# A change to a kernel

A Trainium2 kernel in Tile for eight cores. Each change is traced through the code before it is run; then its result is given, and at the end why.

## The inputs

From the reference program:

~~~python
kernel_name = 'mk_adaln_d2_jaxref_r8_fe2360'
~~~

The reference program's inputs, by name, type and shape, before any split over the cores:

~~~text
L0_attn_x: bfloat16 [8, 512, 128]
L0_attn_w_qkv: bfloat16 [384, 128]
L0_attn_w_proj: bfloat16 [128, 128]
L0_attn_b_proj: bfloat16 [128]
L0_ffn_gamma: bfloat16 [128]
L0_ffn_beta: bfloat16 [128]
L0_ffn_Wg: bfloat16 [8, 128]
L0_ffn_W1: bfloat16 [8, 128, 512]
L0_ffn_b1: bfloat16 [8, 512]
L0_ffn_W2: bfloat16 [8, 512, 128]
L0_ffn_b2: bfloat16 [8, 128]
L0_c: bfloat16 [8, 128]
L0_wmod: bfloat16 [128, 768]
L1_attn_Wq: bfloat16 [128, 128]
L1_attn_bq: bfloat16 [128]
L1_attn_Wk: bfloat16 [128, 128]
L1_attn_bk: bfloat16 [128]
L1_attn_Wv: bfloat16 [128, 1024]
L1_attn_bv: bfloat16 [1024]
L1_attn_gamma: bfloat16 [128]
L1_attn_beta: bfloat16 [128]
L1_ffn_gate_w: bfloat16 [8, 128]
L1_ffn_expert_w: bfloat16 [8, 128, 128]
L1_c: bfloat16 [8, 128]
L1_wmod: bfloat16 [128, 768]
~~~

## The kernel

This version passes the check below.

~~~python
import contextlib
import concourse.tile as tile
from concourse import mybir
import concourse.bass as bass
F32 = mybir.dt.float32
BF = mybir.dt.bfloat16
U32 = mybir.dt.uint32
I32 = mybir.dt.int32
A = mybir.AluOpType
AF = mybir.ActivationFunctionType
ET = mybir.EngineType
X = mybir.AxisListType.X
R8 = ("core_a", "core_b", "hbm")
PIECES = ((0, 1), (2,), (3,))
BOUND = 40.0
def input_shard_spec():
    return {
        "L0_attn_x": (R8, None, None),
        "L0_c": (R8, None),
        "L1_c": (R8, None),
    }
def kernel(tc, ins, outs):
    nc = tc.nc
    V, S, G, T, Y = nc.vector, nc.scalar, nc.gpsimd, nc.tensor, nc.sync
    with contextlib.ExitStack() as st:
        sp = st.enter_context(tc.sbuf_pool(name="sb", bufs=1))
        hp = st.enter_context(tc.sbuf_pool(name="hid", bufs=6))
        tp = st.enter_context(tc.sbuf_pool(name="tail", bufs=3))
        prp = st.enter_context(tc.sbuf_pool(name="pr", bufs=2))
        pp = st.enter_context(tc.psum_pool(name="ps", bufs=1))
        def sb(shape, dt, name):
            return sp.tile(shape, dt, name=name)
        def psb(dt=F32):
            return pp.tile([128, 512], dt, name="b1", tag="b1", bufs=2)
        def psy(shape=(128, 512), dt=F32):
            return pp.tile(list(shape), dt, name="y1", tag="y", bufs=2)
        def psu(shape=(128, 1024), dt=F32):
            return pp.tile(list(shape), dt, name="u1", tag="up", bufs=2)
        ms = st.enter_context(contextlib.ExitStack())
        ms.enter_context(tc.manual_schedule(engines={ET.PE, ET.DVE, ET.Activation, ET.Pool}))
        xt = sb([128, 4, 128], BF, "xt")
        cc_ = sb([128, 2], BF, "cc_")
        wmod = sb([128, 2, 768], BF, "wmod")
        wqkv = sb([128, 3, 128], BF, "wqkv")
        wpr = sb([128, 128], BF, "wpr")
        W1 = sb([128, 8, 512], BF, "W1")
        W2 = sb([128, 8, 4, 128], BF, "W2")
        rows = sb([8, 2, 128], BF, "rows")
        b1r = sb([128, 4096], BF, "b1r")
        b2r = sb([8, 128], BF, "b2r")
        colb = sb([128, 6], BF, "colb")
        bqv = sb([128, 1152], BF, "bqv")
        wq = sb([128, 2, 128], BF, "wq")
        wv = sb([128, 1024], BF, "wv")
        ew = sb([128, 8, 128], BF, "ew")
        def col(i, n):
            Y.dma_start(out=colb[:, i:i + 1], in_=ins[n].rearrange("(d a) -> d a", a=1))
        V.memset(b1r[:], 0.0)
        V.memset(bqv[:], 0.0)
        S.dma_start(out=xt[:], in_=ins["L0_attn_x"][0].rearrange("(c p) d -> p c d", p=128))
        Y.dma_start(out=cc_[:, 0:1], in_=ins["L0_c"].rearrange("a d -> d a"))
        Y.dma_start(out=wmod[:, 0, :], in_=ins["L0_wmod"][:, :])
        col(0, "L0_ffn_gamma")
        col(1, "L0_ffn_beta")
        S.dma_start(out=wqkv[:], in_=ins["L0_attn_w_qkv"].rearrange("(j p) d -> p j d", p=128))
        Y.dma_start(out=cc_[:, 1:2], in_=ins["L1_c"].rearrange("a d -> d a"))
        Y.dma_start(out=wmod[:, 1, :], in_=ins["L1_wmod"][:, :])
        S.dma_start(out=wpr[:], in_=ins["L0_attn_w_proj"][:, :])
        col(4, "L0_attn_b_proj")
        S.dma_start(out=W1[:, 0:4], in_=ins["L0_ffn_W1"][0:4].rearrange("e d f -> d e f"))
        Y.dma_start(out=b1r[0:1, :], in_=ins["L0_ffn_b1"].rearrange("(a e) f -> a (e f)", a=1))
        col(2, "L1_attn_gamma")
        col(3, "L1_attn_beta")
        Y.dma_start(out=W1[:, 4:8], in_=ins["L0_ffn_W1"][4:8].rearrange("e d f -> d e f"))
        Y.dma_start(out=rows[:, 0, :], in_=ins["L0_ffn_Wg"][:, :])
        Y.dma_start(out=wq[:, 0, :], in_=ins["L1_attn_Wq"][:, :])
        Y.dma_start(out=wq[:, 1, :], in_=ins["L1_attn_Wk"][:, :])
        Y.dma_start(out=bqv[0:1, 0:128], in_=ins["L1_attn_bq"].rearrange("(a d) -> a d", a=1))
        Y.dma_start(out=bqv[0:1, 128:1152], in_=ins["L1_attn_bv"].rearrange("(a d) -> a d", a=1))
        Y.dma_start(out=W2[:, 0:4], in_=ins["L0_ffn_W2"][0:4].rearrange("e (k p) d -> p e k d", p=128))
        Y.dma_start(out=wv[:], in_=ins["L1_attn_Wv"][:, :])
        Y.dma_start(out=b2r[:], in_=ins["L0_ffn_b2"][:, :])
        Y.dma_start(out=W2[:, 4:8], in_=ins["L0_ffn_W2"][4:8].rearrange("e (k p) d -> p e k d", p=128))
        Y.dma_start(out=ew[:], in_=ins["L1_ffn_expert_w"].rearrange("e f h -> f e h"))
        Y.dma_start(out=rows[:, 1, :], in_=ins["L1_ffn_gate_w"][:, :])
        S.preload_act_table_set("natural_log_exp_and_others")
        ident = sb([128, 128], BF, "ident")
        mask = sb([128, 128], BF, "mask")
        e127 = sb([128, 1], F32, "e127")
        eps = sb([128, 2], F32, "eps")
        mhalf = sb([128, 2], F32, "mhalf")
        mone = sb([128, 1], F32, "mone")
        L127 = sb([128, 128], BF, "L127")
        onesb = sb([128, 128], BF, "onesb")
        rowc = sb([128, 1], F32, "rowc")
        iota8 = sb([128, 8], U32, "iota8")
        hsel = sb([128, 2, 8], BF, "hsel")
        n0 = sb([128, 4, 128], BF, "n0")
        n1 = sb([128, 4, 128], BF, "n1")
        va = sb([128, 4, 129], BF, "va")
        vp = sb([128, 4, 8, 17], BF, "vp")
        wqp = sb([128, 2, 8, 32], BF, "wqp")
        ind = sb([128, 34], BF, "ind")
        x3n = [sb([128, 128], BF, "x3n%d" % c) for c in range(4)]
        V.memset(ident[:], 0.0)
        V.memset(mask[:], 1.0)
        V.memset(e127[:], 0.0)
        V.memset(eps[:, 0:1], 1e-5)
        V.memset(eps[:, 1:2], 1e-6)
        V.memset(mhalf[:], -0.5)
        V.memset(mone[:], -1.0)
        V.memset(L127[:], 0.0)
        V.memset(L127[:, 127:128], 1.0)
        V.memset(onesb[:], 1.0)
        V.memset(rowc[:], 0.0)
        V.memset(hsel[:], 1.0)
        V.memset(n0[:, :, 127:128], 1.0)
        V.memset(n1[:, :, 127:128], 1.0)
        V.memset(va[:, :, 128:129], 1.0)
        V.memset(vp[:, :, :, 16:17], 1.0)
        V.memset(wqp[:], 0.0)
        V.memset(ind[:], 0.0)
        for c in range(4):
            V.memset(x3n[c][:, 127:128], 1.0)
        def pool_consts():
            G.iota(iota8[:], pattern=[[1, 8]], base=0, channel_multiplier=0)
            mk3 = mask[:].rearrange("p (b e) -> p b e", e=8)
            G.affine_select(out=mk3, in_=mk3, pattern=[[-8, 16], [0, 8]], compare_op=A.is_ge, fill=0.0, base=0, channel_multiplier=1)
            G.affine_select(out=mk3, in_=mk3, pattern=[[8, 16], [0, 8]], compare_op=A.is_ge, fill=0.0, base=7, channel_multiplier=-1)
            G.affine_select(out=hsel[:], in_=hsel[:], pattern=[[128, 2], [-32, 8]], compare_op=A.is_ge, fill=0.0, base=0, channel_multiplier=1)
            G.affine_select(out=hsel[:], in_=hsel[:], pattern=[[-128, 2], [32, 8]], compare_op=A.is_ge, fill=0.0, base=15, channel_multiplier=-1)
            for j in range(4):
                G.affine_select(out=rowc[:], in_=rowc[:], pattern=[[0, 1]], compare_op=A.not_equal, fill=1.0, base=-32 * j - 16, channel_multiplier=1)
            G.affine_select(out=wqp[:, 1, :, 16:17], in_=wqp[:, 1, :, 16:17], pattern=[[0, 8], [0, 1]], compare_op=A.not_equal, fill=1.0, base=-127, channel_multiplier=1)
        G.affine_select(out=ident[:], in_=ident[:], pattern=[[-1, 128]], compare_op=A.not_equal, fill=1.0, base=0, channel_multiplier=1)
        G.affine_select(out=e127[:], in_=e127[:], pattern=[[0, 1]], compare_op=A.not_equal, fill=1.0, base=-127, channel_multiplier=1)
        silh = sb([128, 2, 2], BF, "silh")
        mod = [sb([128, 6], F32, "mod%d" % l) for l in range(2)]
        modp = [sb([128, 2], F32, "modp%d" % l) for l in range(2)]
        gg = [sb([128, 2], F32, "gg%d" % l) for l in range(2)]
        rb = [sb([128, 3, 128], F32, "rb%d" % l) for l in range(2)]
        ENG = (V, G)
        sc = [sb([128, 2], F32, "sc%d" % l) for l in range(2)]
        def mod_exp(l):
            ENG[l].tensor_scalar(out=sc[l][:, 0:1], in0=cc_[:, l:l + 1], scalar1=-80.0, scalar2=None, op0=A.max)
            S.activation(out=sc[l][:, 1:2], in_=sc[l][:, 0:1], func=AF.Exp, scale=-1.0)
        def mod_silu(l):
            E = ENG[l]
            sd = sb([128, 2], F32, "sd%d" % l)
            E.tensor_scalar(out=sd[:, 0:1], in0=sc[l][:, 1:2], scalar1=1.0, scalar2=None, op0=A.add)
            sil = sb([128, 1], F32, "sil%d" % l)
            if l == 0:
                V.reciprocal(out=sd[:, 1:2], in_=sd[:, 0:1])
            else:
                G.tensor_tensor(out=sd[:, 1:2], in0=sd[:, 0:1], in1=mone[:], op=A.pow)
            E.tensor_tensor(out=sil[:], in0=sd[:, 1:2], in1=cc_[:, l:l + 1], op=A.mult)
            E.tensor_copy(out=silh[:, l, 0:1], in_=sil[:])
            E.tensor_tensor(out=silh[:, l, 1:2], in0=sil[:], in1=silh[:, l, 0:1], op=A.subtract)
        def mod_mm(l):
            mp = pp.tile([128, 6, 2], F32, name="y1", tag="y", bufs=2)
            for j in range(6):
                T.matmul(mp[:, j, :], lhsT=wmod[:, l, j * 128:(j + 1) * 128], rhs=silh[:, l, :], start=True, stop=True)
            return mp
        def mod_sum(l, mp):
            if l == 0:
                V.tensor_reduce(out=mod[l][:], in_=mp[:], axis=X, op=A.add)
            else:
                mps = sb([128, 6, 2], F32, "mps")
                S.copy(out=mps[:], in_=mp[:])
                G.tensor_tensor(out=mod[l][:], in0=mps[:, :, 0], in1=mps[:, :, 1], op=A.add)
            ENG[l].tensor_scalar(out=modp[l][:], in0=mod[l][:, 1::3], scalar1=1.0, scalar2=None, op0=A.add)
        mb = [sb([128, 2, 3], BF, "mb%d" % l) for l in range(2)]
        def mod_gates(l):
            for _ in mod_gates_(l):
                pass
        def mod_gates_(l):
            E = ENG[l]
            sg = sb([128, 2], F32, "sg%d" % l)
            E.tensor_scalar(out=sg[:], in0=mod[l][:, 2::3], scalar1=0.0, scalar2=2.0, op0=A.is_ge, op1=A.mult)
            cols = sb([128, 3], F32, "cols%d" % l)
            E.tensor_copy(out=cols[:, 0:1], in_=modp[l][:, 1 - l:2 - l])
            E.tensor_scalar(out=sg[:], in0=sg[:], scalar1=-1.0, scalar2=None, op0=A.add)
            if l == 0:
                yield
            mg = sb([128, 2], F32, "mg%d" % l)
            c0 = 4 - 3 * l
            E.tensor_copy(out=cols[:, 1:2], in_=mod[l][:, c0 - 1:c0])
            E.tensor_tensor(out=mg[:], in0=sg[:], in1=mod[l][:, 2::3], op=A.mult)
            E.tensor_scalar(out=mg[:], in0=mg[:], scalar1=0.25, scalar2=None, op0=A.max)
            E.tensor_tensor(out=gg[l][:], in0=sg[:], in1=mg[:], op=A.mult)
            E.tensor_copy(out=cols[:, 2:3], in_=gg[l][:, 1 - l:2 - l])
            E.tensor_copy(out=mb[l][:, 0, :], in_=cols[:])
            E.tensor_tensor(out=mb[l][:, 1, :], in0=cols[:], in1=mb[l][:, 0, :], op=A.subtract)
        def mod_rows(l):
            pr = psb()
            for i in range(3):
                for k in range(2):
                    T.matmul(pr[:, i * 128:(i + 1) * 128], lhsT=mb[l][:, k, i:i + 1].to_broadcast([128, 128]), rhs=ident[:], start=(k == 0), stop=(k == 1))
            return pr
        def rows_out(l, pr):
            S.copy(out=rb[l][:].rearrange("p a b -> p (a b)"), in_=pr[:, 0:384])
        def fold_matrix(i, nm, E):
            gc = sb([128, 2], F32, nm + "g")
            E.tensor_copy(out=gc[:, 0:1], in_=colb[:, i:i + 1])
            E.tensor_tensor(out=gc[:, 1:2], in0=gc[:, 0:1], in1=e127[:], op=A.mult)
            m = sb([128, 128], BF, nm)
            E.tensor_scalar(out=m[:], in0=ident[:], scalar1=gc[:, 0:1], scalar2=gc[:, 1:2], op0=A.mult, op1=A.subtract)
            E.tensor_copy(out=m[:, 127:128], in_=colb[:, i + 1:i + 2])
            return m
        def bn(src, cs, nm):
            s6 = sb([128, len(cs), 6], F32, nm + "s")
            for i, c in enumerate(cs):
                V.bn_stats(out=s6[:, i, :], in_=src(c))
            return s6
        def aggr(s6, nm):
            mv = sb([128, s6.shape[1], 2], F32, nm + "m")
            for i in range(s6.shape[1]):
                V.bn_aggr(out=mv[:, i, :], in_=s6[:, i, :])
            return mv
        def rstd(mv, n, nm, pool=False):
            r = sb([128, n], F32, nm + "r")
            v = sb([128, n], F32, nm + "v")
            if pool:
                V.tensor_scalar(out=v[:], in0=mv[:, :, 1], scalar1=1e-5, scalar2=None, op0=A.add)
                G.tensor_tensor(out=r[:], in0=v[:], in1=mhalf[:, 0:n], op=A.pow)
            else:
                S.activation(out=v[:], in_=mv[:, :, 1], func=AF.Ln, bias=eps[:, 0:1])
                S.activation(out=r[:], in_=v[:], func=AF.Exp, scale=-0.5)
            return r
        class adaln:
            def __init__(self, xv, l, cs, nm, h, n, pool):
                self.xv, self.l, self.cs, self.nm, self.h, self.n, self.pool = xv, l, cs, nm, h, n, pool
            def bn1(self):
                self.s = bn(self.xv, self.cs, self.nm + "a")
            def r1(self):
                self.mv = aggr(self.s, self.nm + "a")
                self.r = rstd(self.mv, len(self.cs), self.nm + "a", self.pool)
            def t1(self):
                self.t = sb([128, len(self.cs), 128], F32, self.nm + "t")
                for i, c in enumerate(self.cs):
                    V.scalar_tensor_tensor(out=self.t[:, i, :], in0=self.xv(c), scalar=self.mv[:, i, 0:1], in1=rb[self.l][:, 0, :], op0=A.subtract, op1=A.mult)
            def h1(self):
                for i, c in enumerate(self.cs):
                    V.scalar_tensor_tensor(out=self.h[:, c, :], in0=self.t[:, i, :], scalar=self.r[:, i:i + 1], in1=rb[self.l][:, 1, :], op0=A.mult, op1=A.add)
            def bn2(self):
                self.s2 = bn(lambda c: self.h[:, c, :], self.cs, self.nm + "b")
            def r2(self):
                self.mv2 = aggr(self.s2, self.nm + "b")
                self.rr = rstd(self.mv2, len(self.cs), self.nm + "b", self.pool)
            def n1(self):
                for i, c in enumerate(self.cs):
                    V.tensor_scalar(out=self.n[:, c, 0:127], in0=self.h[:, c, 0:127], scalar1=self.mv2[:, i, 0:1], scalar2=self.rr[:, i:i + 1], op0=A.subtract, op1=A.mult)
            def s1(self):
                self.bn1()
                self.r1()
                self.t1()
            def s2_(self):
                self.h1()
                self.bn2()
                self.r2()
        def toT(src, cs):
            p = psb(BF)
            for i, c in enumerate(cs):
                T.transpose(out=p[:, i * 128:(i + 1) * 128], in_=src[:, c, :], identity=ident[:])
            return p
        def toT_out(dst, p, cs):
            V.tensor_copy(out=dst[:, cs[0] * 128:(cs[-1] + 1) * 128], in_=p[:, 0:128 * len(cs)])
        ALL = range(4)
        M0 = fold_matrix(0, "M0", G)
        pool_consts()
        W1f = sb([128, 8, 512], BF, "W1f")
        def fold_half(e, i, p):
            if i == 0:
                T.matmul(p[:], lhsT=M0[:], rhs=W1[:, e, :], start=True, stop=False)
            else:
                T.matmul(p[:], lhsT=L127[:], rhs=b1r[:, e * 512:(e + 1) * 512], start=False, stop=True)
        def fold_W1(e):
            p = psy()
            for i in range(2):
                fold_half(e, i, p)
            return p
        def fold_out(e, p):
            S.copy(out=W1f[:, e, :], in_=p[:])
        def fold(e):
            fold_out(e, fold_W1(e))
        mod_exp(0)
        s6 = bn(lambda c: xt[:, c, :], ALL, "l0")
        mv = aggr(s6, "l0")
        r = rstd(mv, 4, "l0")
        mod_silu(0)
        wT = sb([128, 3, 128], BF, "wT")
        pw = psb(BF)
        for j in (1, 0, 2):
            T.transpose(out=pw[:, j * 128:(j + 1) * 128], in_=wqkv[:, j, :], identity=ident[:])
        S.copy(out=wT[:].rearrange("p a b -> p (a b)"), in_=pw[:, 0:384])
        mp0 = mod_mm(0)
        xh = sb([128, 4, 128], BF, "xh")
        hT = sb([128, 512], BF, "hT")
        pt = psb(BF)
        def hT_out(hf):
            V.tensor_scalar(out=hT[:, hf * 256:hf * 256 + 256], in0=pt[:, hf * 256:hf * 256 + 256], scalar1=modp[0][:, 0:1], scalar2=mod[0][:, 0:1], op0=A.mult, op1=A.add)
        g0 = mod_gates_(0)
        for c in ALL:
            V.tensor_scalar(out=xh[:, c, :], in0=xt[:, c, :], scalar1=mv[:, c, 0:1], scalar2=r[:, c:c + 1], op0=A.subtract, op1=A.mult)
            T.transpose(out=pt[:, c * 128:(c + 1) * 128], in_=xh[:, c, :], identity=ident[:])
            if c == 1:
                mod_sum(0, mp0)
                p0 = psy()
                fold_half(0, 0, p0)
        fold_half(0, 1, p0)
        next(g0)
        hT_out(0)
        hT_out(1)
        mod_exp(1)
        mod_silu(1)
        pk = psu((128, 512))
        pq = psu((128, 512))
        pv = psb()
        ke = sb([128, 2, 512], BF, "ke")
        km = sb([128, 2, 512], BF, "km")
        kf = sb([128, 512], BF, "kf")
        qf = sb([128, 512], BF, "qf")
        for c in ALL:
            T.matmul(pk[:, c * 128:(c + 1) * 128], lhsT=hT[:, c * 128:(c + 1) * 128], rhs=wT[:, 1, :], start=True, stop=True)
        S.activation(out=ke[:, 0, :], in_=pk[:], func=AF.Exp)
        T.matmul(pq[:], lhsT=wT[:, 0, :], rhs=hT[:], start=True, stop=True)
        S.activation(out=ke[:, 1, :], in_=pq[:], func=AF.Exp)
        for c in ALL:
            T.matmul(pv[:, c * 128:(c + 1) * 128], lhsT=hT[:, c * 128:(c + 1) * 128], rhs=wT[:, 2, :], start=True, stop=True)
        for _ in g0:
            pass
        def elu(i, ps, dst):
            V.tensor_scalar(out=km[:, i, :], in0=ke[:, i, :], scalar1=1.0, scalar2=None, op0=A.min)
            V.scalar_tensor_tensor(out=dst[:], in0=ps[:], scalar=0.0, in1=km[:, i, :], op0=A.max, op1=A.add)
        elu(0, pk, kf)
        S.copy(out=va[:, :, 0:128], in_=pv[:].rearrange("p (c d) -> p c d", c=4))
        fold_out(0, p0)
        elu(1, pq, qf)
        pkv = psb()
        for c in ALL:
            T.matmul(pkv[:, 0:129], lhsT=kf[:, c * 128:(c + 1) * 128], rhs=va[:, c, :], start=(c == 0), stop=(c == 3))
        mp1 = mod_mm(1)
        mod_sum(1, mp1)
        p1 = fold_W1(1)
        fold_out(1, p1)
        kvs = sb([128, 2, 128], BF, "kvs")
        ks = sb([128, 1], F32, "ks")
        V.tensor_copy(out=ks[:], in_=pkv[:, 128:129])
        V.tensor_scalar(out=kvs[:, 1, :], in0=mask[:], scalar1=ks[:], scalar2=None, op0=A.mult)
        V.tensor_tensor(out=kvs[:, 0, :], in0=pkv[:, 0:128], in1=mask[:], op=A.mult)
        pden = psu((128, 512))
        pnum = psu((128, 2, 512))
        T.matmul(pden[:], lhsT=kvs[:, 1, :], rhs=qf[:], start=True, stop=True)
        T.matmul(pnum[:, 0, 0:256], lhsT=kvs[:, 0, :], rhs=qf[:, 0:256], start=True, stop=True)
        wps = sb([128, 128], BF, "wps")
        V.tensor_scalar(out=wps[:], in0=wpr[:], scalar1=gg[0][:, 0:1], scalar2=None, op0=A.mult)
        bpc = sb([128, 1], F32, "bpc")
        V.tensor_tensor(out=bpc[:], in0=gg[0][:, 0:1], in1=colb[:, 4:5], op=A.mult)
        pwp = psb(BF)
        T.transpose(out=pwp[:, 0:128], in_=wps[:], identity=ident[:])
        T.matmul(pnum[:, 1, 0:256], lhsT=kvs[:, 0, :], rhs=qf[:, 256:512], start=True, stop=True)
        pr0 = mod_rows(0)
        bpd = sb([128, 128], BF, "bpd")
        V.tensor_scalar(out=bpd[:], in0=ident[:], scalar1=bpc[:], scalar2=None, op0=A.mult)
        wpT = sb([128, 128], BF, "wpT")
        V.tensor_copy(out=wpT[:], in_=pwp[:, 0:128])
        z1 = sb([128, 512], F32, "z1")
        zh = [sb([128, 256], F32, "zh%d" % i) for i in range(2)]
        oT = [sb([128, 256], BF, "oT%d" % i) for i in range(2)]
        x1 = sb([128, 4, 128], F32, "x1")
        def divide(hf):
            sl = slice(hf * 256, hf * 256 + 256)
            S.activation(out=z1[:, sl], in_=pden[:, sl], func=AF.Ln, bias=eps[:, 1:2])
            S.activation(out=zh[hf][:], in_=z1[:, sl], func=AF.Exp, scale=-1.0)
        def divided(hf):
            V.tensor_tensor(out=oT[hf][:], in0=pnum[:, hf, 0:256], in1=zh[hf][:], op=A.mult)
        px = [None, None]
        def proj(hf):
            px[hf] = psb()
            for i in range(2):
                T.matmul(px[hf][:, i * 128:(i + 1) * 128], lhsT=onesb[:], rhs=bpd[:], start=(i == 0), stop=False, skip_group_check=True)
            for i in range(2):
                T.matmul(px[hf][:, i * 128:(i + 1) * 128], lhsT=oT[hf][:, i * 128:(i + 1) * 128], rhs=wpT[:], start=False, stop=(i == 1), skip_group_check=True)
        def proj_out(hf):
            V.tensor_tensor(out=x1[:, 2 * hf:2 * hf + 2, :], in0=px[hf][:, 0:256].rearrange("p (c d) -> p c d", c=2), in1=xt[:, 2 * hf:2 * hf + 2, :], op=A.add)
        divide(0)
        divided(0)
        divide(1)
        proj(0)
        p2 = fold_W1(2)
        rows_out(0, pr0)
        fold_out(2, p2)
        proj_out(0)
        mod_gates(1)
        M1 = fold_matrix(2, "M1", G)
        acc = [sb([128, 128], F32, "acc%d" % c) for c in ALL]
        hg = sb([128, 4, 128], F32, "hg")
        h0 = sb([128, 4, 128], F32, "h0")
        h1 = sb([128, 4, 128], F32, "h1")
        def scaleW2(e):
            G.tensor_tensor(out=W2[:, e], in0=W2[:, e], in1=rb[0][:, 2, :].unsqueeze(1).to_broadcast([128, 4, 128]), op=A.mult)
        def acc_init(a):
            G.tensor_tensor(out=hg[:, a:a + 2, :], in0=h0[:, a:a + 2, :], in1=rb[0][:, 2, :].unsqueeze(1).to_broadcast([128, 2, 128]), op=A.mult)
            for c in (a, a + 1):
                G.tensor_tensor(out=acc[c][:], in0=hg[:, c, :], in1=x1[:, c, :], op=A.add)
        wvf = sb([128, 128], BF, "wvf")
        def qkv_weights():
            pwq = psy()
            T.matmul(pwq[:, 0:256], lhsT=M1[:], rhs=wq[:].rearrange("p a b -> p (a b)"), start=True, stop=True)
            T.matmul(pwq[:, 0:128], lhsT=L127[:], rhs=bqv[:, 0:128], start=False, stop=True, skip_group_check=True)
            wv8 = wv[:].rearrange("p (a b) -> p b a", b=8)
            bv8 = bqv[:, 128:1152].rearrange("p (a b) -> p b a", b=8)
            for i in range(8):
                T.matmul(pwq[:, 256:384], lhsT=M1[:], rhs=wv8[:, i, :], start=(i == 0), stop=False, skip_group_check=True)
                T.matmul(pwq[:, 256:384], lhsT=L127[:], rhs=bv8[:, i, :], start=False, stop=(i == 7), skip_group_check=True)
            return pwq
        def qkv_weights_out(pwq):
            S.activation(out=wqp[:, :, :, 0:16], in_=pwq[:, 0:256].rearrange("p (w h k) -> p w h k", w=2, h=8), func=AF.Copy, scale=0.5)
            S.copy(out=wvf[:], in_=pwq[:, 256:384])
        xnT = sb([128, 512], BF, "xnT")
        nT = sb([128, 512], BF, "nT")
        x1v = lambda c: x1[:, c, :]
        FA = adaln(x1v, 0, (0, 1), "f0", h0, n0, False)
        FB = adaln(x1v, 0, (2, 3), "f1", h0, n0, True)
        FB_s = sb([128, 2, 6], F32, "f1as")
        FA.bn1()
        FA.r1()
        divided(1)
        proj(1)
        p3 = fold_W1(3)
        FA.t1()
        fold_out(3, p3)
        FA.h1()
        scaleW2(0)
        scaleW2(1)
        acc_init(0)
        p4 = fold_W1(4)
        fold_out(4, p4)
        pgw = psb(BF)
        T.transpose(out=pgw[:, 0:8], in_=rows[:, 0, :], identity=ident[0:8, 0:8])
        WgR = sb([128, 8], BF, "WgR")
        WgT = sb([128, 8], BF, "WgT")
        S.copy(out=WgR[:], in_=pgw[:, 0:8])
        FA.bn2()
        FA.r2()
        S.preload_act_table_set("gelu_apprx_tanh_and_others")
        pgw = psb()
        T.matmul(pgw[:, 0:8], lhsT=M0[:], rhs=WgR[:], start=True, stop=True)
        pwq = qkv_weights()
        p5 = fold_W1(5)
        proj_out(1)
        V.bn_stats(out=FB_s[:, 0, :], in_=x1[:, 2, :])
        FA.n1()
        pA = toT(n0, (0, 1))
        V.bn_stats(out=FB_s[:, 1, :], in_=x1[:, 3, :])
        toT_out(xnT, pA, (0, 1))
        V.tensor_copy(out=WgT[:], in_=pgw[:, 0:8])
        FB.s = FB_s
        FB.r1()
        qkv_weights_out(pwq)
        fold_out(5, p5)
        hid = {}
        py = {}
        gts = sb([128, 4, 8], F32, "gts")
        gtb = sb([128, 4, 8], BF, "gtb")
        def up(k, e):
            t = hp.tile([128, 8, 128], BF, name="hidt")
            p = psu((128, 8, 128))
            if k == 0:
                for q in range(4):
                    T.matmul(p[:, 2 * q:2 * q + 2, :].rearrange("p a b -> p (a b)"), lhsT=W1f[:, e, q * 128:(q + 1) * 128], rhs=xnT[:, 0:256], start=True, stop=True)
            else:
                for q in range(8):
                    T.matmul(p[:, q, :], lhsT=W1f[:, 2 * e + q // 4, (q % 4) * 128:(q % 4) * 128 + 128], rhs=xnT[:, (k + 1) * 128:(k + 2) * 128], start=True, stop=True)
            S.activation(out=t[:], in_=p[:], func=AF.Gelu_apprx_tanh)
            hid[k, e] = t
        def dmm(k, e):
            t = hid[k, e]
            p = py[k, e] = psy((128, 2, 128))
            for i in range(2):
                for q in range(4):
                    if k == 0:
                        T.matmul(p[:, i, :], lhsT=t[:, 2 * q + i, :], rhs=W2[:, e, q, :], start=(q == 0), stop=(q == 3))
                    else:
                        T.matmul(p[:, i, :], lhsT=t[:, 4 * i + q, :], rhs=W2[:, 2 * e + i, q, :], start=(q == 0), stop=(q == 3))
        def dacc(k, e):
            p = py[k, e]
            for i in range(2):
                c, x = (i, e) if k == 0 else (k + 1, 2 * e + i)
                V.scalar_tensor_tensor(out=acc[c][:], in0=p[:, i, :], scalar=gts[:, c, x:x + 1], in1=acc[c][:], op0=A.mult, op1=A.add)
        def dacc1(k, e, i):
            c, x = k + 1, 2 * e + i
            V.scalar_tensor_tensor(out=acc[c][:], in0=py[k, e][:, i, :], scalar=gts[:, c, x:x + 1], in1=acc[c][:], op0=A.mult, op1=A.add)
        gT = sb([8, 512], BF, "gT")
        b2s = sb([8, 128], BF, "b2s")
        b2t = sb([128, 256], F32, "b2t")
        def b2_add(hf):
            pg = psb(BF)
            for i in range(2):
                T.transpose(out=pg[0:8, i * 128:(i + 1) * 128], in_=gtb[:, 2 * hf + i, :], identity=ident[:])
            S.copy(out=gT[:, hf * 256:hf * 256 + 256], in_=pg[0:8, 0:256])
            pb = psb()
            for i in range(2):
                c = 2 * hf + i
                T.matmul(pb[:, i * 128:(i + 1) * 128], lhsT=gT[:, c * 128:(c + 1) * 128], rhs=b2s[:], start=True, stop=True)
            if hf == 0:
                for c in range(2):
                    V.tensor_tensor(out=acc[c][:], in0=pb[:, c * 128:(c + 1) * 128], in1=acc[c][:], op=A.add)
            else:
                S.copy(out=b2t[:], in_=pb[:, 0:256])
                for c in (2, 3):
                    G.tensor_tensor(out=acc[c][:], in0=b2t[:, (c - 2) * 128:(c - 1) * 128], in1=acc[c][:], op=A.add)
        qq = sb([128, 2, 512], BF, "qq")
        kk = sb([128, 2, 512], BF, "kk")
        sqr = [sb([128, 2, 512], BF, "sqr%d" % w) for w in range(2)]
        qsh = sb([128, 1], F32, "qsh")
        pqk = {}
        def qk_mm(k):
            cs = PIECES[k]
            n = 128 * len(cs)
            for w in (1, 0):
                p = pqk[k, w] = psb()
                for g in range(2):
                    T.matmul(p[:, g * n:(g + 1) * n], lhsT=wqp[:, w, 4 * g:4 * g + 4, :].rearrange("p a b -> p (a b)"), rhs=nT[:, cs[0] * 128:cs[0] * 128 + n], start=True, stop=True)
        def v_mm(k):
            cs = PIECES[k]
            n = 128 * len(cs)
            pv = psb()
            for i, c in enumerate(cs):
                T.matmul(pv[:, i * 128:(i + 1) * 128], lhsT=nT[:, c * 128:(c + 1) * 128], rhs=wvf[:], start=True, stop=True)
            return pv
        def v_out(k, pv):
            cs = PIECES[k]
            out, in_ = vp[:, cs[0]:cs[-1] + 1, :, 0:16], pv[:, 0:128 * len(cs)].rearrange("p (c h k) -> p c h k", c=len(cs), h=8)
            if k == 0:
                S.copy(out=out, in_=in_)
            else:
                V.tensor_copy(out=out, in_=in_)
        def sq_first(w):
            p = pqk[0, w][:].rearrange("p (g s) -> p g s", g=2)
            S.activation(out=sqr[w][:, :, 0:256], in_=p, func=AF.Square)
        nrm = sb([8, 2], F32, "nrm")
        def norm_mm(w):
            pn = psu((8, 256))
            for g in range(2):
                T.matmul(pn[:], lhsT=hsel[:, g, :], rhs=sqr[w][:, g, 0:256], start=(g == 0), stop=(g == 1))
            return pn
        def norm_max(w, pn):
            V.tensor_reduce(out=nrm[:, w:w + 1], in_=pn[:], axis=X, op=A.max)
        def qk_later(k):
            sl = slice(PIECES[k][0] * 128, PIECES[k][0] * 128 + 128)
            V.tensor_copy(out=kk[:, :, sl], in_=pqk[k, 1][:, 0:256].rearrange("p (g s) -> p g s", g=2))
            shifted_q(k, pqk[k, 0])
        def sq_later(k):
            lo = PIECES[k][0]
            sl = slice(lo * 128, lo * 128 + 128)
            V.tensor_tensor(out=sqr[1][:, :, sl], in0=kk[:, :, sl], in1=kk[:, :, sl], op=A.mult)
            q = qq[:].rearrange("p g (b a) -> p g b a", b=8)[:, :, :, 16 * lo:16 * lo + 16]
            V.tensor_tensor(out=sqr[0][:, :, sl].rearrange("p g (b a) -> p g b a", b=8), in0=q, in1=q, op=A.mult)
        def norm_later(k):
            sl = slice(PIECES[k][0] * 128, PIECES[k][0] * 128 + 128)
            pn = pp.tile([128, 2, 8], F32, name="y1", tag="y", bufs=2)
            for w in range(2):
                for g in range(2):
                    T.matmul(pn[:, w, :], lhsT=sqr[w][:, g, sl], rhs=hsel[:, g, :], start=(g == 0), stop=(g == 1))
            V.tensor_scalar(out=ind[:, 16 * k - 14:16 * k + 2], in0=pn[:].rearrange("p a b -> p (a b)"), scalar1=BOUND, scalar2=None, op0=A.is_gt)
        def shifted_q(k, p, gs=(0, 2)):
            lo, m = 16 * PIECES[k][0], 16 * len(PIECES[k])
            V.tensor_scalar(out=qq[:, gs[0]:gs[1]].rearrange("p g (b a) -> p g b a", b=8)[:, :, :, lo:lo + m], in0=p[:, gs[0] * 8 * m:gs[1] * 8 * m].rearrange("p (g a b) -> p g b a", g=gs[1] - gs[0], b=8), scalar1=qsh[:], scalar2=None, op0=A.add)
        def shift():
            nb = sb([8, 1], BF, "nb")
            V.tensor_scalar(out=nb[:], in0=nrm[:, 0:1], scalar1=nrm[:, 1:2], scalar2=0.51, op0=A.add, op1=A.mult)
            pb = psu((128, 8))
            T.matmul(pb[:], lhsT=nb[:].to_broadcast([8, 128]), rhs=ident[0:8, 0:8], start=True, stop=True)
            yield
            ngm = sb([128, 1], F32, "ngm")
            V.tensor_reduce(out=ngm[:], in_=pb[:], axis=X, op=A.max, negate=True)
            yield
            V.tensor_tensor(out=qsh[:], in0=ngm[:], in1=rowc[:], op=A.mult)
            yield
            V.tensor_scalar(out=ind[0:8, 0:2], in0=nrm[:], scalar1=BOUND, scalar2=None, op0=A.is_gt)
        P = [sb([128, 4, 8, 2, 64], BF, "P%d" % c) for c in ALL]
        def probs(c, ts, lo, hi):
            g = c // 2
            n = hi - lo
            ps = psu((128, 2, 512))
            for k, t in enumerate(ts):
                for i in range(2):
                    j = 32 * ((2 * c + i) % 4)
                    T.matmul(ps[:, i, k * 8 * n:(k + 1) * 8 * n], lhsT=kk[j:j + 32, g, t * 128:(t + 1) * 128], rhs=qq[j:j + 32, g, :].rearrange("p (b a) -> p b a", b=8)[:, :, lo:hi], start=True, stop=True, tile_position=(j, 0))
            src = ps[:, :, 0:len(ts) * 8 * n].rearrange("p i (b a) -> p i b a", a=n)
            dst = P[c][:, ts[0]:ts[-1] + 1].rearrange("p t b i a -> p i (t b) a")[:, :, :, lo:hi]
            S.activation(out=dst, in_=src, func=AF.Exp)
        def later_probs(c):
            probs(c, (0, 1), 32, 48)
            probs(c, (2,), 0, 48)
        def flag(n, engines):
            p = psb()
            T.matmul(p[0:1, 0:n], lhsT=onesb[:, 0:1], rhs=ind[:, 0:n], start=True, stop=True)
            fl = sb([1, 1], I32, "fl%d" % n)
            V.tensor_reduce(out=fl[:], in_=p[0:1, 0:n], axis=X, op=A.max)
            return fl
        class router:
            def __init__(self, cs):
                self.cs = cs
                self.lo, self.n = cs[0], len(cs)
            def tile(self, nm, shape=None, dt=F32):
                return sb([128] + (shape or [self.n, 8]), dt, "%s%d" % (nm, self.lo))
            def mm(self):
                self.pl = psb()
                for i, c in enumerate(self.cs):
                    T.matmul(self.pl[:, i * 8:i * 8 + 8], lhsT=xnT[:, c * 128:(c + 1) * 128], rhs=WgT[:], start=True, stop=True)
            def top(self):
                n = self.n
                self.m8, self.i8 = self.tile("m8"), self.tile("i8", None, U32)
                for i in range(n):
                    V.max(out=self.m8[:, i, :], in_=self.pl[:, i * 8:i * 8 + 8])
                    yield
                self.m8d = self.tile("m8d")
                V.tensor_tensor(out=self.m8d[:], in0=self.m8[:], in1=self.m8[:, :, 0:1].to_broadcast([128, n, 8]), op=A.subtract)
                yield
                for i in range(n):
                    V.max_index(out=self.i8[:, i, :], in_max=self.m8[:, i, :], in_values=self.pl[:, i * 8:i * 8 + 8])
                    yield
                self.oh = [self.tile("oh%d_" % k) for k in range(2)]
                for k in range(2):
                    V.tensor_tensor(out=self.oh[k][:], in0=iota8[:].unsqueeze(1).to_broadcast([128, n, 8]), in1=self.i8[:, :, k:k + 1].to_broadcast([128, n, 8]), op=A.is_equal)
                    yield
            def tanh(self):
                self.th = self.tile("th")
                S.activation(out=self.th[:], in_=self.m8d[:], func=AF.Tanh, scale=0.5)
            def gates(self):
                n, lo = self.n, self.lo
                td, ex, zz, dn, g12 = self.tile("td"), self.tile("ex"), self.tile("zz", [n]), self.tile("dn", [n]), self.tile("g12", [n, 2])
                V.tensor_scalar(out=td[:], in0=self.th[:], scalar1=-1.0, scalar2=1.0, op0=A.mult, op1=A.add)
                yield
                V.reciprocal(out=td[:], in_=td[:])
                yield
                V.scalar_tensor_tensor(out=ex[:], in0=self.th[:], scalar=1.0, in1=td[:], op0=A.add, op1=A.mult)
                yield
                V.tensor_reduce(out=zz[:], in_=ex[:], axis=X, op=A.add)
                yield
                V.tensor_tensor(out=dn[:], in0=ex[:, :, 0], in1=ex[:, :, 1], op=A.add)
                yield
                V.scalar_tensor_tensor(out=dn[:], in0=zz[:], scalar=1e-9, in1=dn[:], op0=A.mult, op1=A.add)
                yield
                V.reciprocal(out=dn[:], in_=dn[:])
                yield
                V.tensor_tensor(out=g12[:], in0=ex[:, :, 0:2], in1=dn[:].unsqueeze(2).to_broadcast([128, n, 2]), op=A.mult)
                yield
                ga = [self.tile("ga%d_" % k) for k in range(2)]
                for k in range(2):
                    V.tensor_tensor(out=ga[k][:], in0=self.oh[k][:], in1=g12[:, :, k:k + 1].to_broadcast([128, n, 8]), op=A.mult)
                    yield
                V.tensor_tensor(out=gts[:, lo:lo + n, :], in0=ga[0][:], in1=ga[1][:], op=A.add)
                yield
        M1b = sb([128, 128], BF, "M1b")
        mbe = sb([128, 1], F32, "mbe")
        dgb = sb([128, 128], BF, "dgb")
        ews = sb([128, 8, 128], BF, "ews")
        def expert_weights():
            G.tensor_tensor(out=mbe[:], in0=modp[1][:, 1:2], in1=e127[:], op=A.mult)
            G.tensor_scalar(out=M1b[:], in0=ident[:], scalar1=modp[1][:, 1:2], scalar2=mbe[:], op0=A.mult, op1=A.subtract)
            G.tensor_copy(out=M1b[:, 127:128], in_=mod[1][:, 3:4])
            G.tensor_scalar(out=dgb[:], in0=ident[:], scalar1=gg[1][:, 1:2], scalar2=None, op0=A.mult)
        def expert_scale(hh):
            G.tensor_tensor(out=ews[:, hh * 4:hh * 4 + 4, :].rearrange("p a b -> p (a b)"), in0=ew[:, hh * 4:hh * 4 + 4, :].rearrange("p a b -> p (a b)"), in1=gg[1][:, 1:2].to_broadcast([128, 512]), op=A.mult)
        pgt_ = {}
        def gate_bf(hf):
            S.copy(out=gtb[:, 2 * hf:2 * hf + 2, :], in_=gts[:, 2 * hf:2 * hf + 2, :])
        def b2_T(hf):
            pg = psb(BF)
            for i in range(2):
                T.transpose(out=pg[0:8, i * 128:(i + 1) * 128], in_=gtb[:, 2 * hf + i, :], identity=ident[:])
            S.copy(out=gT[:, hf * 256:hf * 256 + 256], in_=pg[0:8, 0:256])
        def b2_mm(hf):
            pb = psb()
            for i in range(2):
                c = 2 * hf + i
                T.matmul(pb[:, i * 128:(i + 1) * 128], lhsT=gT[:, c * 128:(c + 1) * 128], rhs=b2s[:], start=True, stop=True)
            for i in range(2):
                c = 2 * hf + i
                V.tensor_tensor(out=acc[c][:], in0=pb[:, i * 128:(i + 1) * 128], in1=acc[c][:], op=A.add)
        x2v = lambda c: acc[c][:]
        L = [adaln(x2v, 1, PIECES[k], "g%d" % k, h1, n1, True) for k in range(3)]
        RA, RB = router((0, 1)), router((2, 3))
        def dn(k, e):
            dmm(k, e)
            dacc(k, e)
        ewT = sb([128, 8, 128], BF, "ewT")
        ewf = sb([128, 8, 128], BF, "ewf")
        gwR = sb([128, 8], BF, "gwR")
        gwT = sb([128, 8], BF, "gwT")
        def experts_T():
            p = psu((128, 8, 128), BF)
            for e in range(8):
                T.transpose(out=p[:, e, :], in_=ews[:, e, :], identity=ident[:])
            return p
        def experts_fold(hh):
            p = psy()
            T.matmul(p[:], lhsT=M1b[:], rhs=ewT[:, hh * 4:hh * 4 + 4, :].rearrange("p a b -> p (a b)"), start=True, stop=False)
            T.matmul(p[:], lhsT=M1b[:], rhs=dgb[:].unsqueeze(1).to_broadcast([128, 4, 128]), start=False, stop=True)
            return p
        def experts_out(hh, p):
            S.copy(out=ewf[:, hh * 4:hh * 4 + 4, :].rearrange("p a b -> p (a b)"), in_=p[:])
        def gate_weights():
            p = psy((128, 8), BF)
            T.transpose(out=p[:], in_=rows[:, 1, :], identity=ident[0:8, 0:8])
            V.tensor_copy(out=gwR[:], in_=p[:])
        def gate_fold():
            p = psy((128, 8))
            T.matmul(p[:], lhsT=M1b[:], rhs=gwR[:], start=True, stop=True)
            V.tensor_copy(out=gwT[:], in_=p[:])
        def run(g, n=99):
            for _ in range(n):
                if next(g, "end") == "end":
                    break
        up(0, 0)
        RA.mm()
        p6 = fold_W1(6)
        ra = RA.top()
        run(ra, 3)
        FB.t1()
        run(ra)
        scaleW2(2)
        fold_out(6, p6)
        RA.tanh()
        up(0, 1)
        p7 = fold_W1(7)
        ra = RA.gates()
        run(ra, 3)
        FB.h1()
        run(ra, 3)
        FB.bn2()
        run(ra, 2)
        FB.r2()
        run(ra)
        scaleW2(3)
        up(0, 2)
        fold_out(7, p7)
        pr1 = mod_rows(1)
        scaleW2(4)
        G.tensor_tensor(out=b2s[:], in0=b2r[:], in1=rb[0][0:8, 2, :], op=A.mult)
        up(0, 3)
        rows_out(1, pr1)
        dn(0, 0)
        FB.n1()
        up(0, 4)
        gate_bf(0)
        dn(0, 1)
        scaleW2(5)
        scaleW2(6)
        acc_init(2)
        scaleW2(7)
        up(0, 5)
        pB = toT(n0, (2, 3))
        toT_out(xnT, pB, (2, 3))
        dn(0, 2)
        expert_weights()
        up(0, 6)
        RB.mm()
        rt = RB.top()
        run(rt, 3)
        dmm(0, 3)
        b2_T(0)
        dacc(0, 3)
        run(rt)
        up(0, 7)
        RB.tanh()
        dn(0, 4)
        b2_mm(0)
        rg = RB.gates()
        run(rg, 4)
        up(1, 0)
        dn(0, 5)
        run(rg, 4)
        up(1, 1)
        dn(0, 6)
        run(rg)
        up(1, 2)
        gate_bf(1)
        dn(0, 7)
        L[0].s1()
        up(1, 3)
        dn(1, 0)
        b2_T(1)
        expert_scale(0)
        L[0].h1()
        L[0].bn2()
        L[0].r2()
        up(2, 0)
        dn(1, 1)
        expert_scale(1)
        up(2, 1)
        L[0].n1()
        b2_mm(1)
        up(2, 2)
        dmm(1, 2)
        up(2, 3)
        p = toT(n1, PIECES[0])
        toT_out(nT, p, PIECES[0])
        dacc(1, 2)
        dn(1, 3)
        qk_mm(0)
        L[1].s1()
        dmm(2, 0)
        sq_first(1)
        sq_first(0)
        pn = norm_mm(1)
        norm_max(1, pn)
        pn = norm_mm(0)
        dacc1(2, 0, 0)
        norm_max(0, pn)
        dmm(2, 1)
        sh = shift()
        run(sh, 1)
        dacc1(2, 0, 1)
        pe = experts_T()
        S.preload_act_table_set("natural_log_exp_and_others")
        S.copy(out=kk[:, :, 0:256], in_=pqk[0, 1][:].rearrange("p (g s) -> p g s", g=2))
        run(sh, 1)
        dmm(2, 2)
        L[1].h1()
        S.copy(out=ewT[:].rearrange("p a b -> p (a b)"), in_=pe[:].rearrange("p a b -> p (a b)"))
        run(sh, 1)
        shifted_q(0, pqk[0, 0], (0, 1))
        L[1].bn2()
        L[1].r2()
        probs(0, (0, 1), 0, 32)
        dacc(2, 1)
        probs(1, (0, 1), 0, 32)
        dmm(2, 3)
        dacc1(2, 2, 0)
        shifted_q(0, pqk[0, 0], (1, 2))
        dacc1(2, 2, 1)
        L[1].n1()
        dacc(2, 3)
        probs(2, (0, 1), 0, 32)
        p = toT(n1, PIECES[1])
        probs(3, (0, 1), 0, 32)
        toT_out(nT, p, PIECES[1])
        L[2].s1()
        run(sh)
        qk_mm(1)
        pf0 = experts_fold(0)
        qk_later(1)
        L[2].h1()
        L[2].bn2()
        L[2].r2()
        experts_out(0, pf0)
        later_probs(0)
        pv = v_mm(0)
        gate_weights()
        L[2].n1()
        p = toT(n1, PIECES[2])
        toT_out(nT, p, PIECES[2])
        v_out(0, pv)
        sq_later(1)
        later_probs(1)
        pf1 = experts_fold(1)
        qk_mm(2)
        qk_later(2)
        sq_later(2)
        experts_out(1, pf1)
        later_probs(2)
        gate_fold()
        norm_later(1)
        norm_later(2)
        pv = v_mm(1)
        v_out(1, pv)
        later_probs(3)
        fl = flag(34, None)
        pv = v_mm(2)
        v_out(2, pv)
        def last_a(c):
            probs(c, (0, 1, 2), 48, 64)
        def last_b(c):
            probs(c, (3,), 0, 64)
        last_a(0)
        last_b(0)
        ms.close()
        rv = nc.values_load(fl[:], engines=[ET.PE, ET.DVE, ET.Activation], min_val=0, max_val=128)
        with tc.If(rv != 0):
            for g in range(2):
                for b in range(4):
                    bs = slice(b * 128, b * 128 + 128)
                    mp4 = prp.tile([128, 4, 32], BF, name="mp4")
                    V.memset(mp4[:], 0.0)
                    for i in range(4):
                        ps = psy()
                        T.matmul(ps[:], lhsT=qq[32 * i:32 * i + 32, g, bs], rhs=kk[32 * i:32 * i + 32, g, :], start=True, stop=True, tile_position=(32 * i, 0))
                        V.tensor_reduce(out=mp4[:, i, 16:17], in_=ps[:], axis=X, op=A.max, negate=True)
                    pm = psy()
                    T.matmul(pm[:, 0:128], lhsT=mp4[:].rearrange("p a b -> p (a b)"), rhs=ident[:], start=True, stop=True)
                    V.tensor_tensor(out=qq[:, g, bs], in0=pm[:, 0:128], in1=qq[:, g, bs], op=A.add)
            for c in ALL:
                for i in range(2):
                    j = 32 * ((2 * c + i) % 4)
                    for t in (ALL if c == 0 else range(3)):
                        n = 64 if c == 0 else 48
                        ps = psy()
                        T.matmul(ps[:, 0:8 * n], lhsT=kk[j:j + 32, c // 2, t * 128:(t + 1) * 128], rhs=qq[j:j + 32, c // 2, :].rearrange("p (b a) -> p b a", b=8)[:, :, 0:n], start=True, stop=True, tile_position=(j, 0))
                        S.activation(out=P[c][:, t, :, i, 0:n], in_=ps[:, 0:8 * n].rearrange("p (b a) -> p b a", a=n), func=AF.Exp)
        mt = st.enter_context(contextlib.ExitStack())
        mt.enter_context(tc.manual_schedule(engines={ET.PE, ET.DVE, ET.Activation, ET.Pool}))
        res = [sb([128, 128], BF, "res%d" % c) for c in ALL]
        every = [sb([128, 8, 128], BF, "every%d" % c) for c in ALL]
        class chunk:
            def __init__(self, c):
                self.c = c
            def av(self, ts):
                c = self.c
                if ts[0] == 0:
                    self.pob = psb() if c < 2 else psy()
                    self.po = self.pob[:, 0:272].rearrange("p (a i b) -> p a i b", a=8, i=2)
                for t in ts:
                    for sr in range(8):
                        T.matmul(self.po[:, sr].rearrange("p i b -> p (i b)"), lhsT=P[c][:, t, sr].rearrange("p i a -> p (i a)"), rhs=vp[:, t, 2 * c:2 * c + 2, :].rearrange("p a b -> p (a b)"), start=(t == 0 and sr == 0), stop=(t == 3 and sr == 7), skip_group_check=True)
            def att(self):
                rc = tp.tile([128, 8], F32, name="rc")
                V.reciprocal(out=rc[:], in_=self.po[:, :, 0, 16])
                at = tp.tile([128, 128], F32, name="at")
                for i in range(2):
                    q = slice(64 * i, 64 * i + 64)
                    V.tensor_tensor(out=at[q].rearrange("p (a b) -> p a b", a=8), in0=self.po[q, :, i, 0:16], in1=rc[q].unsqueeze(2).to_broadcast([64, 8, 16]), op=A.mult)
                self.ag = tp.tile([128, 128], F32, name="ag")
                (G if self.c < 3 else V).tensor_tensor(out=self.ag[:], in0=at[:], in1=rb[1][:, 2, :], op=A.mult)
            def add(self):
                nm = "o%d" % self.c
                self.x3 = tp.tile([128, 128], F32, name="x3")
                V.tensor_tensor(out=self.x3[:], in0=self.ag[:], in1=acc[self.c][:], op=A.add)
                self.mv = aggr(bn(lambda c: self.x3[:], (self.c,), nm), nm)
            def ln(self):
                self.r = rstd(self.mv, 1, "o%d" % self.c)
            def norm(self):
                c = self.c
                V.tensor_scalar(out=x3n[c][:, 0:127], in0=self.x3[:, 0:127], scalar1=self.mv[:, 0, 0:1], scalar2=self.r[:], op0=A.subtract, op1=A.mult)
                T.matmul(self.pob[:, 384:512], lhsT=x3n[c][:], rhs=ident[:], start=True, stop=True, skip_group_check=True)
            def gate(self):
                xT = tp.tile([128, 128], BF, name="xT")
                V.tensor_copy(out=xT[:], in_=self.pob[:, 384:512])
                T.matmul(self.pob[:, 320:328], lhsT=xT[:], rhs=gwT[:], start=True, stop=True, skip_group_check=True)
                self.py = []
                for i in range(2):
                    p = psu((128, 512)) if self.c < 3 else psb()
                    T.matmul(p[:], lhsT=xT[:], rhs=ewf[:, 4 * i:4 * i + 4, :].rearrange("p a b -> p (a b)"), start=True, stop=True)
                    self.py.append(p)
            def pick(self):
                pgt = self.pob[:, 320:328]
                gm = tp.tile([128, 8], F32, name="gm")
                V.max(out=gm[:], in_=pgt)
                gi = tp.tile([128, 8], U32, name="gi")
                V.max_index(out=gi[:], in_max=gm[:], in_values=pgt)
                self.oh = tp.tile([128, 8], F32, name="oh")
                V.tensor_tensor(out=self.oh[:], in0=iota8[:], in1=gi[:, 0:1].to_broadcast([128, 8]), op=A.is_equal)
                self.sy = tp.tile([128, 8, 128], BF, name="sy")
                V.tensor_tensor(out=self.sy[:, 0:4, :], in0=self.py[0][:].rearrange("p (e d) -> p e d", e=4), in1=self.oh[:, 0:4].unsqueeze(2).to_broadcast([128, 4, 128]), op=A.mult)
            def pick_act(self):
                for e in range(4, 8):
                    S.activation(out=self.sy[:, e, :], in_=self.py[1][:, (e - 4) * 128:(e - 3) * 128], func=AF.Copy, scale=self.oh[:, e:e + 1])
                for e in range(8):
                    T.matmul(self.pob[:, 0:128], lhsT=ident[:], rhs=self.sy[:, e, :], start=(e == 0), stop=(e == 7), skip_group_check=True)
            def out(self):
                V.tensor_tensor(out=res[self.c][:], in0=self.pob[:, 0:128], in1=self.x3[:], op=A.add)
        C = [chunk(c) for c in ALL]
        last_a(1)
        C[0].av(ALL)
        last_b(1)
        C[0].att()
        last_a(2)
        last_b(2)
        C[1].av(ALL)
        C[0].add()
        C[0].ln()
        C[1].att()
        last_a(3)
        last_b(3)
        C[2].av(ALL)
        C[0].norm()
        C[0].gate()
        C[1].add()
        C[1].ln()
        C[3].av(ALL)
        C[2].att()
        C[1].norm()
        C[0].pick()
        C[0].pick_act()
        C[1].gate()
        C[2].add()
        C[2].ln()
        C[3].att()
        C[0].out()
        C[2].norm()
        C[3].add()
        C[3].ln()
        C[1].pick()
        C[1].pick_act()
        C[3].norm()
        C[2].gate()
        C[1].out()
        C[3].gate()
        C[2].pick()
        C[2].pick_act()
        C[3].pick()
        C[3].pick_act()
        C[2].out()
        C[3].out()
        mt.close()
        with tc.collective(replica_groups=[list(range(8))], shared_outs=[e[:] for e in every], sems=4) as cc:
            for c in ALL:
                cc.remote_dma_broadcast_einops(every[c][:], res[c][:], remote_sem=cc.sems[c], repeat="R p f -> S p R f")
                cc.wait_inc(cc.sems[c], 16, acquire=[every[c][:]])
                Y.dma_start(out=outs[0][:, c * 128:(c + 1) * 128, :].rearrange("r p d -> p r d"), in_=every[c][:])
~~~

## The check

Each version is built for the chip and then run in the instruction-level simulator with its race detector on. The run must end, and the outputs must be finite and agree with the reference within bounds. A version can fail by a data race, a semaphore race, a deadlock, NaN or inf, wrong values, a read of memory that it has not written, or a refusal by the build. The simulator fills memory that was never written with NaN and refuses most reads of bytes that still belong to an earlier tile. Tile gives a tile its slot at its first write; tiles of one tag take their slots in the order in which the code first writes them, while other ready work may be reordered; a deadlock over slots is found when the kernel is built.

## Change 1, to the kernel above

~~~diff
--- before.py
+++ after.py
@@ -25,7 +25,7 @@
     with contextlib.ExitStack() as st:
         sp = st.enter_context(tc.sbuf_pool(name="sb", bufs=1))
         hp = st.enter_context(tc.sbuf_pool(name="hid", bufs=6))
-        tp = st.enter_context(tc.sbuf_pool(name="tail", bufs=3))
+        tp = st.enter_context(tc.sbuf_pool(name="tail", bufs=4))
         prp = st.enter_context(tc.sbuf_pool(name="pr", bufs=2))
         pp = st.enter_context(tc.psum_pool(name="ps", bufs=1))
         def sb(shape, dt, name):
@@ -936,9 +936,9 @@
                 c = self.c
                 V.tensor_scalar(out=x3n[c][:, 0:127], in0=self.x3[:, 0:127], scalar1=self.mv[:, 0, 0:1], scalar2=self.r[:], op0=A.subtract, op1=A.mult)
                 T.matmul(self.pob[:, 384:512], lhsT=x3n[c][:], rhs=ident[:], start=True, stop=True, skip_group_check=True)
-            def gate(self):
+            def gate(self, cp):
                 xT = tp.tile([128, 128], BF, name="xT")
-                V.tensor_copy(out=xT[:], in_=self.pob[:, 384:512])
+                cp(out=xT[:], in_=self.pob[:, 384:512])
                 T.matmul(self.pob[:, 320:328], lhsT=xT[:], rhs=gwT[:], start=True, stop=True, skip_group_check=True)
                 self.py = []
                 for i in range(2):
@@ -964,41 +964,41 @@
                 V.tensor_tensor(out=res[self.c][:], in0=self.pob[:, 0:128], in1=self.x3[:], op=A.add)
         C = [chunk(c) for c in ALL]
         last_a(1)
+        last_b(1)
         C[0].av(ALL)
-        last_b(1)
-        C[0].att()
         last_a(2)
         last_b(2)
+        C[0].att()
         C[1].av(ALL)
         C[0].add()
         C[0].ln()
-        C[1].att()
         last_a(3)
         last_b(3)
+        C[1].att()
         C[2].av(ALL)
         C[0].norm()
-        C[0].gate()
+        C[0].gate(V.tensor_copy)
         C[1].add()
         C[1].ln()
-        C[3].av(ALL)
         C[2].att()
         C[1].norm()
+        C[3].av(ALL)
+        C[1].gate(S.copy)
+        C[2].add()
+        C[2].ln()
         C[0].pick()
         C[0].pick_act()
-        C[1].gate()
-        C[2].add()
-        C[2].ln()
         C[3].att()
-        C[0].out()
         C[2].norm()
         C[3].add()
         C[3].ln()
         C[1].pick()
         C[1].pick_act()
+        C[2].gate(S.copy)
+        C[0].out()
         C[3].norm()
-        C[2].gate()
+        C[3].gate(S.copy)
         C[1].out()
-        C[3].gate()
         C[2].pick()
         C[2].pick_act()
         C[3].pick()
~~~

### Trace

1. Hunks in order, without judgement.
   - `tail` pool: bufs 3 to 4. Its tags are rc, at, ag, x3, xT, gm, gi, oh and sy.
   - `gate(self, cp)`: the PSUM-to-SBUF copy of `self.pob[:, 384:512]` into `xT` runs on the engine passed in. `C[0]` passes `V.tensor_copy`; chunks 1 to 3 pass `S.copy`.
   - Call order: `last_b(1)` moves before `C[0].av`, `C[0].att` after `last_b(2)`, `C[1].att` after `last_b(3)`, and `C[3].av` after `C[1].norm`.
   - `C[1].gate`, `C[2].add` and `C[2].ln` now precede `C[0].pick`. `C[2].gate` precedes `C[0].out`. `C[3].gate` precedes `C[1].out`. PSUM tags touched: b1, y and up, two slots each.

2. Space. One more buffer per tail tag adds rc 32, at 512, ag 512, x3 512, xT 256, gm 32, gi 32, oh 32 and sy 2048, which is 3968 bytes per partition. The large items are P 32768; W1, W2, b1r and W1f 8192 each; hid 6 × 2048 = 12288; every 8192; qq, kk and sqr 8192; and the tail now 15872. With all the rest the total is about 182 KB, against the roughly 208 KiB usable that the Trainium skill's SBUF page gives. The margin is well over 5 KiB, and PSUM does not grow. Space closes.

3. Is `S.copy(out=xT[:], in_=self.pob[:, 384:512])` legal? ScalarE reads PSUM in any dtype, and the output is bf16 in SBUF. The source was written in fp32 by `T.matmul(self.pob[:, 384:512], lhsT=x3n[c][:], rhs=ident[:], ...)` in `norm`, which precedes `gate` for every chunk. All four calls pass an argument: `V.tensor_copy` once, `S.copy` three times. The shape is 128 × 128 on both sides. Legal and written.

4. Are the probabilities written before each `av`? `last_a(0)` and `last_b(0)` precede the `If`. `C[0].av` reads only `P[0]`. `last_a(1)` and `last_b(1)` precede `C[1].av`; both calls for chunk 2 precede `C[2].av`; both calls for chunk 3 precede `C[3].av`, which is now even later. Every `P[c][:, t, sr]` read has its writer ahead in the code.

5. Regions within one `pob` bank. `av` fills columns 0:272; `att` reads them; `norm` writes 384:512 with `start=True`; `gate` writes 320:328; `pick_act` accumulates into 0:128. A start clears bits over the whole bank, so an open group would be damaged. For chunk 1 the order is av, att, add, ln, norm, gate, pick, pick_act, out, and the other chunks keep the same order. The av group has ended before `norm`. Chunk 1's gate stands between `C[0].gate` and `C[0].pick`, but writes chunk 1's own bank and its own up tiles. During `C[0].pick_act`'s eight accumulating matmuls nothing else starts in chunk 0's bank. Closed.

6. Tail slots. `C[3].add` writes the fourth x3 while `C[0].x3` is still to be read by `C[0].out`, which now comes later on the same VectorE queue. With three slots that would be a cycle. With bufs=4 each chunk has its own x3, as it does for rc, at, ag, xT, gm, gi, oh and sy. No tail tile waits.

7. The up tag. `C[0].gate` fills both slots with `C[0].py`. `C[1].gate` now requests two more before `C[0].pick` and `C[0].pick_act`, the readers, appear. Does PE wait on something that waits on PE?
   - `py[0]` is freed by the sy product in `C[0].pick` on VectorE. Ahead of it on VectorE stand `C[1].add`, `C[2].att`, `C[1].norm` and `C[2].add`. These need `C[1].av` and `C[2].av`, `C[1].ln`, and Pool's ag products. The PE work among them is all ahead of `C[1].gate`. `C[0].pick` itself needs `C[0].gate`'s matmuls, also earlier.
   - `py[1]` is freed by the four activations in `C[0].pick_act`. Ahead on ScalarE are the xT copy of `C[1]`, needing `C[1].norm`'s matmul, and `C[2].ln`, needing `C[2].add`. The activations need `oh`, made on VectorE before the sy product.
   None of these needs a PE instruction behind the blocked matmul. `C[0].pick_act`'s own PE matmuls stand behind it, but they are not readers of `py`. There is no cycle.

8. Had the xT copy of `C[1]` stayed on VectorE, it would also only need `C[1].norm`'s matmul. Moving it to ScalarE adds one wait ahead of `C[2].ln`, satisfied by `C[1].norm`'s matmul, which sits ahead of `C[3].av` on PE. `C[3].av` itself needs a y slot: `C[2].pob` holds one, the other is free after the conditional block, and no other y tile is requested in the tail.

9. `C[2].gate` takes up slots after `C[1].pick` and `C[1].pick_act` in the code, so both readers are already ahead.

10. The b1 tag. `C[3].gate` requests two b1 tiles while the slots belong to `C[0].pob` and `C[1].pob`. `C[0].out`, the last access of the first, is ahead. `C[1].out`, the last access of the second, is the next call after. VectorE's queue before `C[1].out` is `C[2].norm`, `C[3].add`, `C[1].pick`, `C[0].out`, `C[3].norm`. `C[1].out` needs the eight matmuls of `C[1].pick_act`, ahead of `C[2].gate` on PE. The xT copy of `C[3]` is on ScalarE and does not block VectorE. So `C[1].out` runs while PE waits, the slot frees, and the second `py` matmul of `C[3]` proceeds.

11. Could the release be missed because it stands later in the code? A release depends on all of a tile's accessors, so `C[0].pick`, `C[0].pick_act` and `C[1].out` are counted as accessors. Order is held per engine by `manual_schedule`; ready work on VectorE and ScalarE may advance past a blocked PE instruction. Slots are not handed over before the last read, so the new tile neither overwrites nor reads the older one's bytes.

12. Neighbours and the finish. Semaphores are generated from accesses, and the collective section is untouched: `res[c]` is still written once per chunk by `out`, all before `mt.close()`. Arithmetic is unchanged apart from the copying engine.

13. Weighing: no fault found. The riskiest accesses are the early slot requests of `C[1].gate` (up) and `C[3].gate` (second b1 tile). They are closed by `self.sy[:, 0:4, :]` on VectorE with the `S.activation` lines of `pick_act`, and by `C[1].out`; none of these waits for later PE work. The residual risk is a build-time slot deadlock if such late releases were handled more strictly. The forecast is a pass.

Verdict before the run: it passes the check (chance of passing: 85 in 100).

### Result

The version passed the check.

## Why change 1 passed

A near version deadlocked:

~~~text
concourse.bass_interp.DeadlockException: Deadlock detected!
Tile x3_1778 (needed by I-1779, InstTensorTensor from kernel.py::931) is waiting for a slot of tag 'x3' (without tag= or offset=, a tile's tag is its name) of pool 'tail' (bufs=3); all of that tag's slots are held by x3_1609, x3_1680, x3_1739.
If the tiles on a line above must be live at the same time, raise bufs= for their tag or give some of them another tag.
Core 0, ins I-1781, InstBNStats from kernel.py::213 deadlocked waiting for instruction I-1779, InstTensorTensor from kernel.py::931 to complete in instruction I-1781
[cut]
~~~

From that version to this one:

~~~diff
--- before.py
+++ after.py
@@ -26,5 +26,5 @@
         sp = st.enter_context(tc.sbuf_pool(name="sb", bufs=1))
         hp = st.enter_context(tc.sbuf_pool(name="hid", bufs=6))
-        tp = st.enter_context(tc.sbuf_pool(name="tail", bufs=3))
+        tp = st.enter_context(tc.sbuf_pool(name="tail", bufs=4))
         prp = st.enter_context(tc.sbuf_pool(name="pr", bufs=2))
         pp = st.enter_context(tc.psum_pool(name="ps", bufs=1))
~~~

The place that could most easily have broken is `self.x3 = tp.tile([128, 128], F32, name="x3")` in `C[3].add`. Change 1 moves `C[0].out` from before `C[2].norm` to after `C[2].gate`, so its last read, `in1=self.x3[:]`, now follows `C[3].add` on VectorE, and four x3 tiles are live at once. `tc.sbuf_pool(name="tail", bufs=4)` gives each chunk its own slot.

The near version differs only in `bufs=3`. Its message says x3_1778, needed by I-1779, waits for tag 'x3' of pool 'tail', whose three slots are held by x3_1609, x3_1680 and x3_1739. The bn_stats I-1781 in turn waits for I-1779. The message names neither the holders' chunks nor the missing release. The code settles both: tag x3 has one tile per chunk, first written in the code's order, so the holders are chunks 0, 1 and 2, and the first release due is `C[0].out`: under `tc.manual_schedule` it stands behind the blocked add on the same engine.

The rule comes from the code's order and the message: a tile's slot is freed only after its last access, and that access cannot be queued behind the write that needs the slot. In the earlier passing kernel three slots sufficed because `C[0].out()` preceded `C[3].add()`.

On a chip. No chip run of this version is shown, and a pass in the simulator leaves that open.

The trace in hindsight. The forecast was right. Step 6 decided it: it saw that `C[0].out` now follows `C[3].add` on VectorE, that "With three slots that would be a cycle", and that four slots remove it; the near run shows just that tag and pool. Recounted, a tail set is 3968 bytes and four are 15872. The pass settles, for the simulator, the doubts of steps 7 and 10 over the early up and b1 requests. Step 2's 182 KB total is not itemised in full, and step 13's residual doubt about stricter handling of late releases was a guess at the builder.

To carry over. When calls of a software pipeline are reordered under a manual schedule, count for each tail tag how many tiles are first written before the oldest one's last read on the same engine, and compare that count with `bufs`.
